# Attention pipeline: new PSUM homes for the value norms and router logits, with the PE and ACT order rearranged around them

A Trainium2 kernel in raw Bass, reviewed for correctness before it was run.

## The reference

~~~python
import numpy as np
import jax
import jax.numpy as jnp
def _softmax(x, axis=-1):
    return jax.nn.softmax(x, axis=axis)
def _gelu(x):
    return jax.nn.gelu(x, approximate=True)
def _silu(x):
    return jax.nn.silu(x)
def _sigmoid(x):
    return jax.nn.sigmoid(x)
def _layernorm(x, axis=-1, eps=1e-05):
    m = jnp.mean(x, axis=axis, keepdims=True)
    v = jnp.var(x, axis=axis, keepdims=True)
    return (x - m) / jnp.sqrt(v + eps)
def _scatter_add(tgt, idx, src, axis=0):
    return tgt.at[idx].add(src)
def _segment_sum(src, seg, n):
    return jax.ops.segment_sum(src, seg, n)
kernel_name = 'mk_flamingo_gated_d1_seqx_r4_52eeda'
def setup_inputs(seed: int=0):
    np.random.seed(seed)
    _w = jnp.asarray
    def _rec_inputs():
        import jax
        import jax.numpy as jnp
        _rk = jax.random.key(seed)
        x = -0.0003929 + 0.9999 * jax.random.normal(jax.random.fold_in(_rk, 1), (16, 256, 256), jnp.float32)
        _lenS = 256 - jax.random.randint(jax.random.fold_in(_rk, 7), (16,), 0, max(1, 256 // 4) + 1, jnp.int32)
        _lenS2 = 256 - jax.random.randint(jax.random.fold_in(_rk, 8), (16,), 0, max(1, 256 // 4) + 1, jnp.int32)
        _ctx_768P = jax.random.normal(jax.random.fold_in(_rk, 11), (16, 16, 192), jnp.float32)
        _ctx_768c = jax.random.dirichlet(jax.random.fold_in(_rk, 511), 0.3 * jnp.ones((16,), jnp.float32), (16, 256))
        _ctx_768t = jnp.einsum('bsk,bkd->bsd', _ctx_768c, _ctx_768P)
        _ctx_768t = _ctx_768t * jax.lax.rsqrt(jnp.mean(jnp.square(_ctx_768t)) + 1e-12) * 0.953939
        ctx_768 = -7.36909e-05 + 0.999899 * (_ctx_768t + 0.3 * jax.random.normal(jax.random.fold_in(_rk, 611), (16, 256, 192), jnp.float32))
        _g = jax.random.normal(jax.random.fold_in(_rk, 9001), (2, 1), jnp.float32)
        _g = jnp.sign(_g) * jnp.maximum(jnp.abs(_g), 1.0) + (_g == 0) * 1.0
        g_xattn = _g[0]
        g_ffn = _g[1]
        return (x, ctx_768, g_xattn, g_ffn)
    x, ctx_768, g_xattn, g_ffn = _rec_inputs()
    def _L0_xattn_setup():
        import jax, jax.numpy as jnp
        import numpy as np
        EPS = 1e-08
        key = jax.random.key(seed)
        kv, kt, k1, k2, k3, k4 = jax.random.split(key, 6)
        B, S = (16, 256)
        VD, TD, H = (256, 192, 128)
        visual_features = jax.random.normal(kv, (B, S, VD), dtype=jnp.float32)
        text_features = jax.random.normal(kt, (B, S, TD), dtype=jnp.float32)
        Wv = jax.random.normal(k1, (H, VD), dtype=jnp.float32) * (1.0 / np.sqrt(VD))
        bv = jax.random.normal(k2, (H,), dtype=jnp.float32) * 0.01
        Wt = jax.random.normal(k3, (H, TD), dtype=jnp.float32) * (1.0 / np.sqrt(TD))
        bt = jax.random.normal(k4, (H,), dtype=jnp.float32) * 0.01
        return {'visual_features': visual_features, 'text_features': text_features, 'Wv': Wv, 'bv': bv, 'Wt': Wt, 'bt': bt}
    _L0_xattn_all = _L0_xattn_setup()
    _L0_xattn_in = {k: v for k, v in _L0_xattn_all.items() if k in ('Wv', 'bv', 'Wt', 'bt')}
    del _L0_xattn_all
    def _L0_ffn_setup():
        import jax, jax.numpy as jnp
        import numpy as np
        B, S, D = (4, 1024, 256)
        H = 1024
        RH = 256
        E = 16
        K = 2
        NS = 1
        def _swiglu(x, w1, w2, w3):
            return jax.nn.silu(x @ w1) * (x @ w2) @ w3
        key = jax.random.key(seed)
        ks = jax.random.split(key, 9)
        s = 0.02
        return {'x': jax.random.normal(ks[0], (B, S, D), dtype=jnp.float32), 'router_w': jax.random.normal(ks[1], (D, E), dtype=jnp.float32) * s, 'expert_bias': jnp.zeros((E,), dtype=jnp.float32), 'shared_w1': jax.random.normal(ks[2], (NS, D, H), dtype=jnp.float32) * s, 'shared_w2': jax.random.normal(ks[3], (NS, D, H), dtype=jnp.float32) * s, 'shared_w3': jax.random.normal(ks[4], (NS, H, D), dtype=jnp.float32) * s, 'routed_w1': jax.random.normal(ks[5], (E, D, RH), dtype=jnp.float32) * s, 'routed_w2': jax.random.normal(ks[6], (E, D, RH), dtype=jnp.float32) * s, 'routed_w3': jax.random.normal(ks[7], (E, RH, D), dtype=jnp.float32) * s}
    _L0_ffn_all = _L0_ffn_setup()
    _L0_ffn_in = {k: v for k, v in _L0_ffn_all.items() if k in ('router_w', 'expert_bias', 'shared_w1', 'shared_w2', 'shared_w3', 'routed_w1', 'routed_w2', 'routed_w3')}
    del _L0_ffn_all
    return {'x': x, 'ctx_768': ctx_768, 'g_xattn': g_xattn, 'g_ffn': g_ffn, 'L0_xattn_Wv': _L0_xattn_in['Wv'], 'L0_xattn_bv': _L0_xattn_in['bv'], 'L0_xattn_Wt': _L0_xattn_in['Wt'], 'L0_xattn_bt': _L0_xattn_in['bt'], 'L0_ffn_router_w': _L0_ffn_in['router_w'], 'L0_ffn_expert_bias': _L0_ffn_in['expert_bias'], 'L0_ffn_shared_w1': _L0_ffn_in['shared_w1'], 'L0_ffn_shared_w2': _L0_ffn_in['shared_w2'], 'L0_ffn_shared_w3': _L0_ffn_in['shared_w3'], 'L0_ffn_routed_w1': _L0_ffn_in['routed_w1'], 'L0_ffn_routed_w2': _L0_ffn_in['routed_w2'], 'L0_ffn_routed_w3': _L0_ffn_in['routed_w3']}
def reference(x, ctx_768, g_xattn, g_ffn, L0_xattn_Wv, L0_xattn_bv, L0_xattn_Wt, L0_xattn_bt, L0_ffn_router_w, L0_ffn_expert_bias, L0_ffn_shared_w1, L0_ffn_shared_w2, L0_ffn_shared_w3, L0_ffn_routed_w1, L0_ffn_routed_w2, L0_ffn_routed_w3):
    import jax
    import jax.numpy as jnp
    def _L0_xattn_ref(visual_features, text_features, Wv, bv, Wt, bt):
        import jax, jax.numpy as jnp
        import numpy as np
        EPS = 1e-08
        v = jnp.einsum('bsd,hd->bsh', visual_features, Wv) + bv
        t = jnp.einsum('bsd,hd->bsh', text_features, Wt) + bt
        dots = jnp.einsum('bih,bjh->bij', v, t)
        vn = jnp.linalg.norm(v, axis=-1)
        tn = jnp.linalg.norm(t, axis=-1)
        denom = jnp.maximum(vn[:, :, None] * tn[:, None, :], EPS)
        return dots / denom
    def _L0_ffn_ref(x, router_w, expert_bias, shared_w1, shared_w2, shared_w3, routed_w1, routed_w2, routed_w3):
        import jax, jax.numpy as jnp
        import numpy as np
        B, S, D = (4, 1024, 256)
        H = 1024
        RH = 256
        E = 16
        K = 2
        NS = 1
        def _swiglu(x, w1, w2, w3):
            return jax.nn.silu(x @ w1) * (x @ w2) @ w3
        shared_out = jnp.sum(jax.vmap(lambda w1, w2, w3: _swiglu(x, w1, w2, w3))(shared_w1, shared_w2, shared_w3), axis=0)
        scores = jax.nn.sigmoid(x @ router_w)
        sel_scores = scores + expert_bias
        _, top_idx = jax.lax.top_k(sel_scores, K)
        top_scores = jnp.take_along_axis(scores, top_idx, axis=-1)
        gates = jnp.sum(jax.nn.one_hot(top_idx, E, dtype=scores.dtype) * top_scores[..., None], axis=-2)
        xf = x.reshape(-1, D)
        gf = gates.reshape(-1, E).T
        def body(acc, ws):
            w1, w2, w3, g = ws
            return (acc + _swiglu(xf, w1, w2, w3) * g[:, None], None)
        routed_out, _ = jax.lax.scan(body, jnp.zeros_like(xf), (routed_w1, routed_w2, routed_w3, gf))
        return shared_out + routed_out.reshape(x.shape)
    x = x + jnp.tanh(g_xattn[0]) * _L0_xattn_ref(_layernorm(x, axis=-1), ctx_768, L0_xattn_Wv, L0_xattn_bv, L0_xattn_Wt, L0_xattn_bt)
    x = x + jnp.tanh(g_ffn[0]) * _L0_ffn_ref(_layernorm(x, axis=-1), L0_ffn_router_w, L0_ffn_expert_bias, L0_ffn_shared_w1, L0_ffn_shared_w2, L0_ffn_shared_w3, L0_ffn_routed_w1, L0_ffn_routed_w2, L0_ffn_routed_w3)
    return x
_drawn_inputs = setup_inputs
def setup_inputs(seed=0):
    import zlib
    import numpy as np
    out = dict(_drawn_inputs(seed))
    spreads = {'L0_ffn_expert_bias': (0.0, 0.548)}
    factors = {'L0_xattn_bv': 8.0,
     'L0_xattn_bt': 45.38,
     'L0_ffn_router_w': 6.001,
     'L0_ffn_routed_w1': 4.494,
     'L0_ffn_routed_w2': 4.444,
     'L0_ffn_routed_w3': 4.441,
     'L0_ffn_shared_w1': 3.619,
     'L0_ffn_shared_w2': 3.582,
     'L0_ffn_shared_w3': 3.586}
    for name, (base, spread) in spreads.items():
        noise = np.random.default_rng([zlib.crc32(name.encode()), seed]).standard_normal(out[name].shape)
        drawn = base * np.exp(spread * noise) if base else spread * noise
        out[name] = jnp.asarray(drawn.astype(out[name].dtype))
    for name, factor in factors.items():
        out[name] = (out[name] * factor).astype(out[name].dtype)
    return out
~~~

## The kernel before

This version passed the check below.

Parts that the change does not touch are left out, as marked.

~~~python
import concourse.bass as bass
from concourse import mybir
from contextlib import ExitStack
P = 128
def flamingo_block(nc, x, x_t, ctx_t, g_xattn, g_ffn, wv_t, bv, wt_t, bt, router_w, expert_bias,
                   shared_w1, shared_w2, shared_w3, routed_w1, routed_w2, routed_w3, out):
    F32, F16, I32, U32 = mybir.dt.float32, mybir.dt.float16, mybir.dt.int32, mybir.dt.uint32
    ALU = mybir.AluOpType
    ACT = mybir.ActivationFunctionType
    AX = mybir.AxisListType
    ds = bass.ds
    B, S, D = x.shape
    TOK = B * S
    NT = TOK // P
    CW = 512
    TPC = CW // P
    NC = TOK // CW
    KD = D // P
    TD = ctx_t.shape[0]
    KT = TD // 2
    H = wv_t.shape[1]
    E = router_w.shape[1]
    SH = shared_w1.shape[2]
    J = SH // P
    RH = routed_w1.shape[2]
    PARTS = 2
    PR = P // PARTS
    NRUN = -(-((2 * TOK + E * (PR - 1)) // PR) // PARTS)
    NRUN += NRUN % 2
    NBLK = -(-NRUN // 8) * 8
    NW = NBLK // 4
    WE = 2 * KD * RH + (RH // P) * D
    WH = WE // 2
    W3E = 2 * KD * RH
    WSH = 2 * KD * SH + J * D
    W3S = 2 * KD * SH
    WSCALE = 64.0
    LN_EPS = 1e-5
    INV_EPS = 1e8
    TINY = 1e-30
    x_tiles = x.rearrange("b s d -> (b s) d").rearrange("(t p) d -> p t d", p=P)
    out_tiles = out.rearrange("b s d -> (b s) d").rearrange("(t p) d -> p t d", p=P)
    xrow = nc.dram_tensor("xrow", (TOK, D), F32, kind="Internal").ap()
    xtd = nc.dram_tensor("xtd", (NC * P, 2 * KD * CW), F16, kind="Internal").ap()
    slot_token = nc.dram_tensor("slot_token", (P * NBLK, 1), I32, kind="Internal").ap()
    yrow = nc.dram_tensor("yrow", (NRUN * P, D), F32, kind="Internal").ap()
    xrow_tiles = xrow.rearrange("(t p) d -> p t d", p=P)
    ctx = ExitStack()
    with ctx:
        def sb(name, shape, dt):
            return ctx.enter_context(nc.sbuf_tensor(name, shape, dt))
        def sem(name):
            return ctx.enter_context(nc.semaphore(name))
        X = sb("X", [P, NT, D], F32)
        WR = sb("WR", [P, E * 2 * WE], F16)
        WS = sb("WS", [P, 2, WSH], F16)
        XTC = sb("XTC", [P, 2, 2, KD, CW], F16)
        GS = sb("GS", [P, 2, 2, CW], F16)
        SIL = sb("SIL", [P, 2, CW], F32)
        G = sb("G", [P, 2, CW], F32)
        STAGE = sb("STAGE", [P, 2, WE], F32)
        ROWS = sb("ROWS", [P, 8, D], F32)
        XG = ROWS[:, 0:4, :]
        YS = ROWS[:, 4:8, :]
        YG = ROWS[:, :, :].rearrange("p (t k) d -> p t k d", k=2)
        XTB = sb("XTB", [P, 4, 2, KD, P], F16)
        GT = sb("GT", [P, 2, 2, RH // P, P], F16)
# ... lines 68 to 74 left out
        LTS = sb("LTS", [P, P], F32)
# ... lines 76 to 116 left out
        SHST = arena([WSH])
        TT = arena([TOK])
        SQT = arena([2, CW])
        XT01 = arena([2 * KD, CW])
        VT = arena([CW])
        SQV = arena([CW])
        M = arena([TPC, D])
        SLOT = 2 * WE
        arena_at[0] = E * SLOT - 2 * 2 * TOK
        CTX_FROM = -(-arena_at[0] // SLOT)
        CTX = arena([2, TOK])
        rows_f = ROWS[:, :, :].rearrange("p a b -> p (a b)").rearrange("p (s k n) -> p s k n", s=2, k=KD)
        XT = [XT01[:, 0:KD, :], XT01[:, KD:2 * KD, :], rows_f[:, 0], rows_f[:, 1], SIL[:, :, :], G[:, :, :]]
        SDROW = GS[:, :, :, :].rearrange("p a b n -> p (a b n)").bitcast(F32)
        BVR = GT[:, :, :, :, :].rearrange("p a b k n -> p (a b k n)").bitcast(F32)[:, 0:H]
# ... lines 132 to 135 left out
        XHL = stage_f[:, TPC * D + KD * CW:TPC * D + 2 * KD * CW].bitcast(F16)\
# ... lines 137 to 141 left out
        SCS = arena([NT, E])
        SEL = arena([NT, E])
        EQ = arena([NT, E])
        RE = arena([NT, E])
        OH0 = arena([NT, E])
        OH1 = arena([NT, E])
        OHS = arena([NT, E])
        INCA = arena([NT // 2 + NT, E])
        INCB = arena([NT // 2 + NT, E])
        PA = arena([NT, E])
        PB = arena([NT, E])
        UNDER = -(-arena_at[0] // SLOT)
# ... lines 154 to 156 left out
        CUT_ORDER = [(e - 1, raw_slot(e)) for e in range(CTX_FROM, E)] + [(E - 1, STAGE[:, 0, :])]
        EARLY = len(CUT_ORDER) - 1
        CUT_ORDER += [(e - 1, raw_slot(e)) for e in range(UNDER + 1, CTX_FROM - 1)] + [(CTX_FROM - 2, STAGE[:, 1, :])]
        LATE = len(CUT_ORDER)
        CUT_ORDER += [(e - 1, raw_slot(e)) for e in range(1, UNDER)] + [(UNDER - 1, STAGE[:, 0, :])]
        assert sorted(e for e, _ in CUT_ORDER) == list(range(E))
        OH = [OH0, OH1]
# ... lines 164 to 177 left out
        bank = [ctx.enter_context(nc.psum_tensor(f"bank{i}", [P, CW], F32)) for i in range(8)]
        HIDDEN = ((bank[2], bank[5]), (bank[0], bank[1]))
        SHARED_ROWS = (bank[3], bank[4])
        XB = (bank[2], bank[5])
        GB = (bank[3], bank[6])
        YB = (bank[4], bank[7])
        GATED = ((GS[:, 0, 0, :], GS[:, 0, 1, :]), (GS[:, 1, 0, :], GS[:, 1, 1, :]),
# ... lines 185 to 222 left out
        n_mm = sem("n_mm")
        vn_sq = sem("vn_sq")
        rv_own = sem("rv_own")
        rv_ready = sem("rv_ready")
        m_ready = sem("m_ready")
        dot = sem("dot")
        added = sem("added")
        cos_done = sem("cos_done")
        s2 = sem("s2")
        s2_aggr = sem("s2_aggr")
# ... lines 233 to 242 left out
        lt_mm = sem("lt_mm")
        lt_out = sem("lt_out")
        st_rows = sem("st_rows")
        st_xt = sem("st_xt")
# ... lines 247 to 271 left out
        odd_w3 = sem("odd_w3")
        xg = [sem(f"xg{i}") for i in range(4)]
        b_tx = sem("b_tx")
        b_xhi = sem("b_xhi")
        b_xlo = sem("b_xlo")
        b_h = sem("b_h")
        b_sil = sem("b_sil")
        b_g = sem("b_g")
        b_tg = sem("b_tg")
        b_ghi = sem("b_ghi")
        b_glo = sem("b_glo")
        b_y = sem("b_y")
        b_yev = sem("b_yev")
        st_y = [sem(f"st_y{i}") for i in range(4)]
        yg = [sem(f"yg{i}") for i in range(4)]
        cmb = sem("cmb")
        st_out = sem("st_out")
        NSMALL = 3 * 16
        CTX_PARTS = (0, CW, 2 * CW, 4 * CW, 6 * CW, 8 * CW)
        WP = WSH // NC
        LAST = NC - 1
        HW = CW // 2
        NORM_TILES = ((0, NT // 4), (NT // 4, NT))
        FILL = 8
        NCA = NC // 2
        NSA = NCA * J
        POOL_FROM, POOL_TO = 2, J + 1
        def blocks_in_slot(u):
            return (NRUN - u + 3) // 4
        EX = 4
        NSE = NSA + EX
        def based(c):
            return c + 1 if c < NCA else c + 2
        CUTS = [0] * (J + 5) + [2, 1] * 10 + [1] * 2 + [0]
        assert len(CUTS) == NSE and sum(CUTS) == 2 * E
        FIRST, LEFT = NSE + 4, NC * J - 1 - (NSE + 4)
        TILES = {FIRST + q: (q + 1) * NT // LEFT - q * NT // LEFT for q in range(LEFT)}
        assert sum(TILES.values()) == NT
        def odd_half(w, b):
            e = (w >> (4 * (b % 4 + 2))) & (E - 1)
            return WR[:, :].rearrange("p (e h n) -> p e h n", e=E, h=2)[:, ds(e, 1), :, :]\
                .rearrange("p a h n -> p (a h) n")
        block = ctx.enter_context(nc.Block())
        @block.sync
        def _(sp):
            sp.dma_start(wt[:, :, :], wt_t.rearrange("(k p) h -> p k h", p=KT)).then_inc(ld_text, 16)
            sp.dma_start(btc[:, :], bt.rearrange("(p o) -> p o", o=1)).then_inc(ld_text, 16)
            xt_k = x_t.rearrange("(k p) n -> p k n", p=P)
            def load_xt(c):
# ... lines 321 to 410 left out
        def _(pool):
            pool.memset(rw[:, :, :], 0.0).then_inc(rw_pad, 1)
            pool.memset(ident[:, :], 0.0).then_inc(c_mem, 1)
            pool.memset(before[:, :], 1.0).then_inc(c_mem, 1)
            pool.memset(ones[:, :], 1.0)
            pool.memset(zero_idx[:, :], 0)
            pool.iota(tokid[:, :], pattern=[[P, NT]], base=0, channel_multiplier=1)
# ... lines 418 to 439 left out
            def add_attention(c):
                for u in range(2):
                    pool.wait_ge(cos_done, c * 2 + (u + 1))
                    xs = X[:, ds(c * TPC + 2 * u, 2), :]
                    pool.tensor_tensor(xs, xs, M[:, 2 * u:2 * u + 2, :], ALU.add).then_inc(added, 1)
# ... lines 445 to 463 left out
            def scatter(t):
                u = t // 4 % 2
                if t >= 8 and t % 4 == 0:
                    pool.wait_ge(scat[u], t // 8 * (8 * 16))
                for k in range(2):
                    pool.indirect_dma_start(out=slot_token, in_=tokid[:, t:t + 1], in_offset=None,
                                            out_offset=bass.IndirectOffsetOnAxis(
                                                ap=sloti[:, k, t:t + 1].bitcast(U32), axis=0))\
# ... lines 472 to 479 left out
            def fetch(b):
                u = b % 4
                if b >= 4:
                    pool.wait_ge(b_tx, b - 3)
                pool.indirect_dma_start(out=XG[:, u, :], out_offset=None, in_=xrow,
                                        in_offset=bass.IndirectOffsetOnAxis(
                                            ap=idx[:, b:b + 1].bitcast(U32), axis=0)).then_inc(xg[u], 16)
# ... lines 487 to 491 left out
            def bring(t):
# ... lines 493 to 495 left out
                for k in range(2):
                    pool.indirect_dma_start(out=YG[:, u, k, :], out_offset=None, in_=yrow,
                                            in_offset=bass.IndirectOffsetOnAxis(
                                                ap=posi[:, k, t:t + 1].bitcast(U32), axis=0))\
# ... lines 500 to 503 left out
        def _(act):
# ... lines 505 to 513 left out
            act.activation(tg[:, :], gates_in[:, :], ACT.Tanh).then_inc(tanh_done, 1)
            act.preload_act_table(ACT.Sqrt)
            act.wait_ge(ld_text, 32)
            def text(c):
# ... lines 518 to 520 left out
                if c >= 2:
                    act.wait_ge(t_norm, c - 1)
                act.activation(SQT[:, u, :], bank[u][:, :], ACT.Square, bias=btc[:, :]).then_inc(t_sq, 1)
            def deviation1(i):
                tiles = slice(*NORM_TILES[i])
                act.wait_ge(ve1_ready, i + 1)
                act.activation(tmp1[:, tiles], var1[:, tiles], ACT.Sqrt).then_inc(sd1_ready, 1)
            def deviation_rows(i):
                act.wait_ge(sd_t, i + 1)
                for b, at, n in (((3, 0, 2 * P),), ((3, 2 * P, 2 * P), (4, 4 * P, 4 * P)))[i]:
                    last = act.activation(SDROW[0:TPC, at:at + n], bank[b][0:TPC, at % CW:at % CW + n], ACT.Copy)
                last.then_inc(sdrow_ready, 1)
            def lead_v(c, first=False):
                act.wait_ge(v_mm, c + 1)
                if not first:
                    act.wait_ge(n_mm, c)
                act.activation(SQV, bank[5][:, :], ACT.Square).then_inc(v_sqr, 1)
                if not first:
                    act.wait_ge(dot, c * 2)
                act.activation(VT, bank[5][:, :], ACT.Copy, scale=tg[:, 0:1]).then_inc(v_sq, 1)
            def lead_norm(c, first=False):
                act.wait_ge(n_mm, c + 1)
                if not first:
                    act.wait_ge(rv_ready, c)
                act.activation(vn[:, :], bank[2][:, 0:TPC], ACT.Sqrt).then_inc(vn_sq, 1)
            def scales(c, first=False):
                act.wait_ge(rv_ready, c + 1)
                act.wait_ge(rb, c + 1)
                for u in range(2):
                    if not first:
                        act.wait_ge(added, c * 2 + (u - 1))
                    for i in range(2):
                        last = act.activation(M[:, 2 * u + i, :], bank[6][:, u * D:(u + 1) * D], ACT.Copy,
                                              scale=rv[:, 2 * u + i:2 * u + i + 1])
                    last.then_inc(m_ready, 1)
            def lag(c, first=False):
                for u in range(2):
                    act.wait_ge(t2, c * 2 + (u + 1))
                    if u == 0 and not first:
                        act.wait_ge(lt_mm, c)
                        act.wait_ge(hl2, c)
                        act.wait_ge(st_xt, c * 16)
                    half = bank[3 + u][:, :].rearrange("p (k n) -> p k n", k=KD)
                    act.activation(X2T[:, :, u * D:(u + 1) * D], half, ACT.Copy).then_inc(x2f, 1)
                    act.activation(XHL[:, 0, :, u * D:(u + 1) * D], half, ACT.Copy).then_inc(x2t, 1)
            def logits(c, at, first=False):
                act.wait_ge(lt_mm, c + 1)
                if not first:
                    act.wait_ge(r_mm, c)
                act.activation(LTS[:, :], at, ACT.Copy).then_inc(lt_out, 1)
            def weights_hi(c):
                act.activation(WS[:, 0, ds(c * WP, WP)], SHST[:, ds(c * WP, WP)], ACT.Copy, scale=WSCALE)\
                    .then_inc(ws_hi, 1)
            def deviation(c):
                act.wait_ge(ve2_ready, c + 1)
                act.activation(sd2[:, :], ve2[:, :], ACT.Sqrt).then_inc(sd2_ready, 1)
            text(0)
            text(1)
            text(2)
            text(3)
            deviation1(0)
            text(4)
            text(5)
            act.wait_ge(sdrow_zero, 1)
            deviation_rows(0)
            text(6)
            lead_v(0, True)
            text(7)
            act.wait_ge(t_norm, NC)
            act.activation(tn[:, :], bank[2][:, 0:NT], ACT.Sqrt).then_inc(t_sqrt, 1)
            lead_norm(0, True)
            scales(0, True)
            deviation1(1)
            lead_v(1)
            deviation_rows(1)
            lead_norm(1)
            deviation(0)
            scales(1)
            lag(0, True)
            act.wait_ge(ld_shared, 48)
            weights_hi(0)
            weights_hi(1)
            lead_v(2)
            logits(0, bank[1][:, 0:P], True)
            lead_norm(2)
            deviation(1)
            weights_hi(2)
            with act.Fori(2, LAST) as c:
                scales(c)
                lag(c - 1)
                lead_v(c + 1)
                logits(c - 1, bank[1][:, 0:P])
                lead_norm(c + 1)
                deviation(c)
                weights_hi(c + 1)
            scales(LAST)
            lag(LAST - 1)
            def silu(n, j, first=False):
                a = j % 2
                act.wait_ge(s_h, n + 1)
                if not first:
                    act.wait_ge(s_g, n - 1)
                act.activation(SIL[:, a, :], HIDDEN[a][0][:, :], ACT.Silu, scale=1.0 / WSCALE).then_inc(s_sil, 1)
            def hidden_hi(n, j):
                a = j % 2
                act.wait_ge(s_g, n + 1)
                if n >= 3:
                    act.wait_ge(s_y, n - 2)
                act.activation(GATED[n % 3][0], G[:, a, :], ACT.Copy).then_inc(s_ghi, 1)
            def routed_hi(m, h):
                e, raw = CUT_ORDER[m]
                if h == 0:
                    act.wait_ge(ld_raw[m], 48)
                    if m >= 1:
                        act.wait_ge(w_lo, 2 * m - 1)
                act.activation(WR[:, e * SLOT + h * WH:e * SLOT + (h + 1) * WH], raw[:, h * WH:(h + 1) * WH],
                               ACT.Copy, scale=WSCALE).then_inc(w_hi, 1)
            act.preload_act_table(ACT.Silu)
            silu(0, 0, True)
            act.preload_act_table(ACT.Sqrt)
            deviation(LAST)
            act.preload_act_table(ACT.Silu)
            logits(LAST - 1, bank[6][:, 0:P])
            silu(1, 1, True)
            hidden_hi(0, 0)
            hidden_hi(1, 1)
            lag(LAST)
            silu(2, 2)
            logits(LAST, bank[6][:, P:2 * P])
            hidden_hi(2, 2)
            silu(3, 3)
# ... lines 652 to 669 left out
            def x_hi(b):
# ... lines 671 to 673 left out
                act.activation(XTB[:, b % 4, 0], XB[b % 2][:, 0:KD * P].rearrange("p (k n) -> p k n", k=KD), ACT.Copy)\
                    .then_inc(b_xhi, 1)
            def r_silu(b, u, first=False):
                act.wait_ge(b_h, b + 1)
                if not first:
                    act.wait_ge(b_g, b - 1)
                act.activation(SIL[:, u, 0:RH], bank[u][:, 0:RH], ACT.Silu, scale=1.0 / WSCALE).then_inc(b_sil, 1)
            def g_hi(b, u, first=False):
                act.wait_ge(b_tg, b + 1)
                if not first:
                    act.wait_ge(b_y, b - 1)
                act.activation(GT[:, u, 0], GB[u][:, 0:RH].rearrange("p (k n) -> p k n", k=RH // P), ACT.Copy)\
                    .then_inc(b_ghi, 1)
            def odd_second(b, w, first=False):
                if not first:
                    act.wait_ge(b_y, b - 1)
                act.activation(W3[:, b % 2], odd_half(w, b)[:, :, W3E:WE], ACT.Copy).then_inc(odd_w3, 1)
# ... lines 691 to 726 left out
        def _(dve):
# ... lines 728 to 737 left out
            def variances(i):
                tiles = slice(*NORM_TILES[i])
                dve.tensor_tensor(gsum[:, tiles], st[:, tiles, 1], st[:, tiles, 4], ALU.subtract)
                link1(dve.tensor_tensor(var1[:, tiles], st[:, tiles, 2], st[:, tiles, 5], ALU.add))
                dve.tensor_scalar(gsum[:, tiles], gsum[:, tiles], 0.5, None, ALU.mult)
                link1(dve.tensor_scalar(var1[:, tiles], var1[:, tiles], 1.0 / D, LN_EPS, ALU.mult, ALU.add))
                link1(dve.tensor_tensor(rstd1[:, tiles], gsum[:, tiles], gsum[:, tiles], ALU.mult))
                dve.tensor_tensor(var1[:, tiles], var1[:, tiles], rstd1[:, tiles], ALU.add).then_inc(ve1_ready, 1)
            def inverse_deviations(i):
                tiles = slice(*NORM_TILES[i])
                dve.wait_ge(sd1_ready, i + 1)
                link1(dve.reciprocal(rstd1[:, tiles], tmp1[:, tiles]))
                dve.tensor_scalar(clip1[:, tiles], rstd1[:, tiles], INV_EPS, None, ALU.mult).then_inc(clip1_ready, 1)
            def inverse_norm(c, first=False):
                dve.wait_ge(vn_sq, c + 1)
                if not first:
                    dve.wait_ge(m_ready, c * 2)
                dve.tensor_scalar(vn[:, :], vn[:, :], TINY, None, ALU.max).then_inc(rv_own, 1)
                dve.wait_ge(rv_own, c + 1)
                dve.reciprocal(rv[:, :], vn[:, :]).then_inc(rv_ready, 1)
            def attend(c):
                for u in range(2):
                    dve.wait_ge(dot, c * 2 + (u + 1))
                    dve.wait_ge(m_ready, c * 2 + (u + 1))
                    for i in range(2):
                        last = dve.scalar_tensor_tensor(out=M[:, 2 * u + i, :], in0=M[:, 2 * u + i, :],
                                                        scalar=clip1[:, ds(c * TPC + (2 * u + i), 1)],
                                                        in1=bank[u][:, i * D:(i + 1) * D],
                                                        op0=ALU.min, op1=ALU.mult)
                    last.then_inc(cos_done, 1)
            def statistics2(c):
                for u in range(2):
# ... lines 770 to 775 left out
            def deviations2(c):
# ... lines 777 to 781 left out
                dve.wait_ge(s2_aggr, c + 1)
                dve.tensor_scalar(ve2[:, :], mv2[:, :, 1], LN_EPS, None, ALU.add).then_inc(ve2_ready, 1)
            def normalise2(c, first=False):
                dve.wait_ge(sd2_ready, c + 1)
                dve.reciprocal(rs2[:, :], sd2[:, :]).then_inc(s2_rs, 1)
                dve.wait_ge(s2_rs, c + 1)
                if not first:
                    dve.wait_ge(t2, c * 2)
                    dve.wait_ge(st_rows, c * 16)
# ... lines 791 to 802 left out
            dve.wait_ge(tanh_done, 1)
            dve.tensor_scalar(tgs[:, :], tg[:, 1:2], 1.0 / WSCALE, None, ALU.mult).then_inc(tgs_done, 1)
            dve.wait_ge(cs_mm, 1)
            for k in range(KD):
# ... lines 807 to 850 left out
            PADT = NT // 2
            PADE = E // 2
# ... lines 853 to 915 left out
            def block_experts(ends):
# ... lines 917 to 919 left out
                link(dve.tensor_reduce(bef[:, :], ended[:, :, :], AX.X, ALU.add))
                dve.tensor_scalar(bef[:, :], bef[:, :], float(E - 1), None, ALU.min).then_inc(bef_ready, 1)
            def block_words():
                dve.wait_ge(word_mm, 1)
                dve.tensor_copy(blk_word[:, :], bank[6][0:1, 0:PARTS * NW]).then_inc(routed_ok, 1)
            def add_shared(c, combined=None, steps=J):
                dve.wait_ge(s_y, c * J + steps)
                if combined is not None:
# ... lines 928 to 933 left out
            def add_routed(t, slot, count, chunks):
# ... lines 935 to 937 left out
                for k in range(2):
                    if k == 1:
                        dve.wait_ge(cmb, t * 2 + 1)
                    dve.scalar_tensor_tensor(out=xs, in0=YG[:, slot, k, :], scalar=gate[:, k, ds(t, 1)],
                                             in1=xs, op0=ALU.mult, op1=ALU.add).then_inc(cmb, 1)
            def gate_hidden(n, j, first=False, pool=None):
                a = j % 2
                dve.wait_ge(s_sil, n + 1)
# ... lines 946 to 1023 left out
            def x_lo(b):
                dve.wait_ge(b_xhi, b + 1)
                dve.tensor_tensor(XTB[:, b % 4, 1], XB[b % 2][:, 0:KD * P].rearrange("p (k n) -> p k n", k=KD),
                                  XTB[:, b % 4, 0], ALU.subtract).then_inc(b_xlo, 1)
            def gated(b, u, first=False):
                dve.wait_ge(b_sil, b + 1)
                if not first:
                    dve.wait_ge(b_tg, b - 1)
                dve.scalar_tensor_tensor(out=G[:, u, 0:RH], in0=bank[u][:, RH:2 * RH], scalar=1.0 / WSCALE,
# ... lines 1033 to 1037 left out
            def rows(b):
# ... lines 1039 to 1042 left out
                dve.tensor_copy(YS[:, u, :], YB[b % 2][:, 0:D]).then_inc(b_yev, 1)
            def odd_first(b, w, first=False):
                if not first:
                    dve.wait_ge(b_h, b - 1)
                dve.tensor_copy(W12[:, b % 2], odd_half(w, b)[:, :, 0:W3E]).then_inc(odd_w12, 1)
# ... lines 1048 to 1109 left out
        def _(pe):
            pe.wait_ge(c_ready, 1)
            for i in range(FILL):
                pe.matmul(bank[7][:, 0:P], ident[:, :], ones[:, :], start=True, stop=True)
            pe.wait_ge(ld_text, 32)
            def t_norms(c):
                u = c % 2
                pe.wait_ge(t_sq, c + 1)
                for k in range(TPC):
                    last = pe.matmul(bank[2][:, c * TPC + k:c * TPC + k + 1], SQT[:, u, k * P:(k + 1) * P],
                                     ones[:, 0:1], start=True, stop=True)
                last.then_inc(t_norm, 1)
            def text(c):
# ... lines 1123 to 1133 left out
            def column_sums():
                for k in range(KD):
                    last = pe.matmul(bank[6][:, 0:H], ones[:, :], wv[:, k, :], start=(k == 0), stop=(k == KD - 1))
                last.then_inc(cs_mm, 1)
            def deviation_rows(i):
# ... lines 1139 to 1142 left out
                last.then_inc(sd_t, 1)
            def values(c, first=False):
                pe.wait_ge(ld_xt[c], 16)
                if first:
                    pe.wait_ge(wv_ready, 1)
                    pe.wait_ge(bv4_ready, 1)
                else:
                    pe.wait_ge(v_sq, c)
                for k in range(KD):
                    pe.matmul(bank[5][:, :], wv[:, k, :], XT[c % 6][:, k, :], start=(k == 0), stop=False,
                              skip_group_check=True)
                pe.wait_ge(sdrow_ready, 1 if c < 2 else 2)
                for i in range(TPC):
                    last = pe.matmul(bank[5][:, i * P:(i + 1) * P], BV4[:, i, :], SDROW[:, c * P:(c + 1) * P],
                                     start=False, stop=(i == TPC - 1), skip_group_check=True)
                last.then_inc(v_mm, 1)
            def row_norms(c, first=False):
                if first:
                    pe.wait_ge(rt_ready, 1)
                else:
                    pe.wait_ge(m_ready, c * 2)
                for i in range(TPC):
                    last = pe.matmul(bank[6][:, i * P:(i + 1) * P], rt[:, ds(c * TPC + i, 1)].to_broadcast([P, P]),
                                     ident[:, :], start=True, stop=True)
                last.then_inc(rb, 1)
            def v_norms(c, first=False):
                pe.wait_ge(v_sqr, c + 1)
                pe.wait_ge(t_sqrt, 1) if first else pe.wait_ge(vn_sq, c)
                for k in range(TPC):
                    last = pe.matmul(bank[2][:, k:k + 1], SQV[:, k * P:(k + 1) * P], ones[:, 0:1],
                                     start=True, stop=True)
                last.then_inc(n_mm, 1)
            def dots(c, first=False, logits=None):
                pe.wait_ge(v_sq, c + 1)
                for u in range(2):
                    if not first:
                        pe.wait_ge(cos_done, c * 2 + (u - 1))
                    if u == 1 and logits is not None:
                        pe.wait_ge(lt_out, logits + 1)
                    for i in range(2):
                        last = pe.matmul(bank[u][:, i * D:(i + 1) * D], VT[:, (2 * u + i) * P:(2 * u + i + 1) * P],
                                         TT[:, ds(c * CW + u * S, S)], start=True, stop=True)
                    last.then_inc(dot, 1)
            def transpose2(c):
                pe.wait_ge(xl2, c + 1)
                for u in range(2):
                    if c == 0:
                        pe.wait_ge(sdrow_ready, 2)
                    else:
                        pe.wait_ge(x2t, c * 2 + (u - 1))
                    for k in range(KD):
                        for i in range(2):
                            last = pe.transpose(bank[3 + u][:, k * D + i * P:k * D + (i + 1) * P],
                                                XL2[:, 2 * u + i, k * P:(k + 1) * P], ident[:, :])
                    last.then_inc(t2, 1)
            def router(c, at):
                pe.wait_ge(x2f, c * 2 + 2)
                for k in range(KD):
                    for i in range(TPC):
                        last = pe.matmul(at[32 * i:32 * i + 32, :], rw[:, k, :], X2T[:, k, i * P:(i + 1) * P],
                                         start=(k == 0), stop=(k == KD - 1), tile_position=(0, 32 * i))
                last.then_inc(lt_mm, 1)
            def router_rows(c):
                pe.wait_ge(lt_out, c + 1)
                pe.matmul(bank[7][:, ds(c * (TPC * E), TPC * E)], LTS[:, :],
                          ident[:, :].rearrange("p (i s) -> p i s", s=32)[:, :, 0:E],
                          start=True, stop=True).then_inc(r_mm, 1)
            text(0)
            text(1)
            pe.wait_ge(ld_small, NSMALL)
            column_sums()
            text(2)
            text(3)
            text(4)
            text(5)
            deviation_rows(0)
            text(6)
            values(0, True)
            text(7)
            t_norms(LAST)
            dots(0, True)
            v_norms(0, True)
            row_norms(0, True)
            values(1)
            deviation_rows(1)
            row_norms(1)
            v_norms(1)
            dots(1)
            values(2)
            transpose2(0)
            pe.wait_ge(cos_done, 4)
            router(0, bank[1][:, 0:P])
            row_norms(2)
            v_norms(2)
            for c in range(2, LAST):
                router_rows(c - 2)
                dots(c, logits=c - 2)
                transpose2(c - 1)
                values(c + 1)
                pe.wait_ge(cos_done, c * 2 + 2)
                router(c - 1, bank[1][:, 0:P])
                row_norms(c + 1)
                v_norms(c + 1)
            dots(LAST, logits=LAST - 2)
            router_rows(LAST - 2)
            transpose2(LAST - 1)
            def ranks():
                pe.wait_ge(ohs_ready, 1)
                pe.matmul(bank[6][:, :], before[:, :], OHS.rearrange("p a b -> p (a b)"), start=True, stop=True)\
                    .then_inc(rank, 1)
                pe.wait_ge(sig, 1)
                pe.matmul(bank[7][:, :], ones[:, :], OHS.rearrange("p a b -> p (a b)"), start=True, stop=True)\
                    .then_inc(rank, 1)
            def words():
                pe.wait_ge(bef_ready, 1)
                for s in range(PARTS):
                    last = pe.matmul(bank[6][0:1, s * NW:(s + 1) * NW], bef[0:NBLK, s:s + 1], pack[0:NBLK, :],
                                     start=True, stop=True)
                last.then_inc(word_mm, 1)
            def hidden(n, u, j, first=False, load=None, products=(0, 1)):
                a = j % 2
                if load is not None:
                    pe.wait_ge(ld_xtc[u], load)
                if not first:
                    pe.wait_ge(s_g, n - 1)
                for w in products:
                    acc = HIDDEN[a][w]
                    for k in range(KD):
                        at = (w * KD + k) * SH + j * P
                        for m, (wx, xx) in enumerate(((0, 0), (0, 1), (1, 0))):
                            last = pe.matmul(acc[:, :], WS[:, wx, at:at + P], XTC[:, u, xx, k, :],
                                             start=(k == 0 and m == 0), stop=(k == KD - 1 and m == 2))
                if 1 in products:
                    last.then_inc(s_h, 1)
            def shared_rows(n, j, evacuated=None, half=None):
                a = j % 2
                if isinstance(n, int) and POOL_FROM <= n < POOL_TO:
                    pe.wait_ge(s_glo0, n + 1 - POOL_FROM)
                elif isinstance(n, int) and n < POOL_FROM:
                    pe.wait_ge(s_glo, n + 1)
                else:
                    pe.wait_ge(s_glo, n + (1 - (POOL_TO - POOL_FROM) + (half or 0)))
                if evacuated is not None:
                    pe.wait_ge(s_base, evacuated)
                at = W3S + j * D
                for i in range(TPC) if half is None else (2 * half, 2 * half + 1):
                    acc = SHARED_ROWS[i // 2][:, (i % 2) * D:(i % 2 + 1) * D]
                    for m, (gx, wx) in enumerate(((0, 0), (0, 1), (1, 0))):
                        last = pe.matmul(acc, GATED[n % 3][gx][:, i * P:(i + 1) * P], WS[:, wx, at:at + D],
                                         start=(n in (NSE, n - j) and m == 0 and i % 2 == 0),
                                         stop=((j == J - 1 or n == NSE - 1) and m == 2),
                                         skip_group_check=True)
                last.then_inc(s_y, 1)
            def late_rows(n):
                shared_rows(n, n % J, based(n // J - 1) if n % J == 0 and n > 0 else None)
            def steps(start, end, with_routing=False):
                for n in range(start, end):
                    c, j = n // J, n % J
                    hidden(n, c % 2, j, load=(c // 2 * 16 + 16) if j == 0 else None)
                    late_rows(n - 2)
                    if with_routing and n == 7:
                        ranks()
                    if with_routing and n == 13:
                        words()
            pe.wait_ge(ws_lo, NC)
            pe.wait_ge(v_sq, NC)
            pe.wait_ge(vn_sq, NC)
            hidden(0, 0, 0, first=True, load=16)
            pe.wait_ge(m_ready, 2 * NC)
            router(LAST - 1, bank[6][:, 0:P])
            pe.wait_ge(cos_done, 2 * NC)
            hidden(1, 0, 1, first=True)
            hidden(2, 0, 2)
            router_rows(LAST - 1)
            transpose2(LAST)
            hidden(3, 0, 3)
            router(LAST, bank[6][:, P:2 * P])
            pe.wait_ge(x2t, 2 * NC)
            late_rows(0)
# ... lines 1322 to 1325 left out
            LAST_WORD = (NRUN - 1) // 4 * 4 - 2
# ... lines 1327 to 1340 left out
            def block_hidden(b, e):
# ... lines 1342 to 1346 left out
                for k in range(KD):
# ... lines 1348 to 1350 left out
                    for m, (xx, w) in enumerate(((0, hi), (0, lo), (1, hi))):
                        for s in range(PARTS):
                            part = slice(s * PR, (s + 1) * PR)
                            last = pe.matmul(bank[u][part, :], XTB[:, b % 4, xx, k, part], w[s],
                                             start=(k == 0 and m == 0), stop=(k == KD - 1 and m == 2),
                                             tile_position=(0, s * PR))
                last.then_inc(b_h, 1)
# ... lines 1358 to 1364 left out
            def block_rows(b, e):
# ... lines 1366 to 1370 left out
                for k in range(RH // P):
# ... lines 1372 to 1374 left out
                    for m, (gx, w) in enumerate(((0, hi), (0, lo), (1, hi))):
                        for s in range(PARTS):
                            part = slice(s * PR, (s + 1) * PR)
                            last = pe.matmul(YB[u][part, 0:D], GT[:, u, gx, k, part], w[s],
                                             start=(k == 0 and m == 0), stop=(k == RH // P - 1 and m == 2),
                                             tile_position=(0, s * PR))
                last.then_inc(b_y, 1)
# ... lines 1382 to 1413 left out
_INS = ["x", "x_t", "ctx_t", "g_xattn", "g_ffn", "wv_t", "bv", "wt_t", "bt", "router_w", "expert_bias",
        "shared_w1", "shared_w2", "shared_w3", "routed_w1", "routed_w2", "routed_w3"]
def kernel(x, ctx_768, g_xattn, g_ffn, L0_xattn_Wv, L0_xattn_bv, L0_xattn_Wt, L0_xattn_bt, L0_ffn_router_w,
# ... lines 1417 to 1429 left out
    for name, a in zip(_INS, given):
        a = np.ascontiguousarray(a)
        arrays[f"in_{name}"] = a
        args.append(nc.dram_tensor(f"in_{name}", a.shape, mybir.dt.from_np(a.dtype), kind="ExternalInput").ap())
    args.append(nc.dram_tensor("out", tuple(x.shape), mybir.dt.float32, kind="ExternalOutput").ap())
# ... lines 1435 to 1438 left out
~~~

## The change

The change takes the router's transposed logits out of bank 1, so that a chunk's attention dot products no longer share a bank with them. The logits move to columns 128 to 255 of bank 2. The per-chunk value norms leave bank 2 for four columns of bank 7 that, of the router rows, only the last chunk's will claim. With that coupling gone, PE issues the dots and the next chunk's values first in each trip and the router last. ACT evacuates the next values before the lagging transposes, and takes the norm's square root before the logits.

~~~diff
--- before.py
+++ after.py
@@ -292,8 +292,10 @@
         LAST = NC - 1
         HW = CW // 2
         NORM_TILES = ((0, NT // 4), (NT // 4, NT))
         FILL = 8
+        ROUTED = bank[2][:, P:2 * P]
+        VNORMS = bank[7][:, LAST * (TPC * E):LAST * (TPC * E) + TPC]
         NCA = NC // 2
         NSA = NCA * J
         POOL_FROM, POOL_TO = 2, J + 1
         def blocks_in_slot(u):
@@ -541,9 +543,9 @@
             def lead_norm(c, first=False):
                 act.wait_ge(n_mm, c + 1)
                 if not first:
                     act.wait_ge(rv_ready, c)
-                act.activation(vn[:, :], bank[2][:, 0:TPC], ACT.Sqrt).then_inc(vn_sq, 1)
+                act.activation(vn[:, :], VNORMS, ACT.Sqrt).then_inc(vn_sq, 1)
             def scales(c, first=False):
                 act.wait_ge(rv_ready, c + 1)
                 act.wait_ge(rb, c + 1)
                 for u in range(2):
@@ -595,23 +597,23 @@
             deviation_rows(1)
             lead_norm(1)
             deviation(0)
             scales(1)
+            lead_v(2)
             lag(0, True)
+            lead_norm(2)
+            logits(0, ROUTED, True)
             act.wait_ge(ld_shared, 48)
             weights_hi(0)
             weights_hi(1)
-            lead_v(2)
-            logits(0, bank[1][:, 0:P], True)
-            lead_norm(2)
             deviation(1)
             weights_hi(2)
             with act.Fori(2, LAST) as c:
                 scales(c)
+                lead_v(c + 1)
                 lag(c - 1)
-                lead_v(c + 1)
-                logits(c - 1, bank[1][:, 0:P])
                 lead_norm(c + 1)
+                logits(c - 1, ROUTED)
                 deviation(c)
                 weights_hi(c + 1)
             scales(LAST)
             lag(LAST - 1)
@@ -1168,18 +1170,16 @@
             def v_norms(c, first=False):
                 pe.wait_ge(v_sqr, c + 1)
                 pe.wait_ge(t_sqrt, 1) if first else pe.wait_ge(vn_sq, c)
                 for k in range(TPC):
-                    last = pe.matmul(bank[2][:, k:k + 1], SQV[:, k * P:(k + 1) * P], ones[:, 0:1],
+                    last = pe.matmul(VNORMS[:, k:k + 1], SQV[:, k * P:(k + 1) * P], ones[:, 0:1],
                                      start=True, stop=True)
                 last.then_inc(n_mm, 1)
-            def dots(c, first=False, logits=None):
+            def dots(c, first=False):
                 pe.wait_ge(v_sq, c + 1)
                 for u in range(2):
                     if not first:
                         pe.wait_ge(cos_done, c * 2 + (u - 1))
-                    if u == 1 and logits is not None:
-                        pe.wait_ge(lt_out, logits + 1)
                     for i in range(2):
                         last = pe.matmul(bank[u][:, i * D:(i + 1) * D], VT[:, (2 * u + i) * P:(2 * u + i + 1) * P],
                                          TT[:, ds(c * CW + u * S, S)], start=True, stop=True)
                     last.then_inc(dot, 1)
@@ -1196,8 +1196,10 @@
                                                 XL2[:, 2 * u + i, k * P:(k + 1) * P], ident[:, :])
                     last.then_inc(t2, 1)
             def router(c, at):
                 pe.wait_ge(x2f, c * 2 + 2)
+                if not isinstance(c, int) or 0 < c < LAST - 1:
+                    pe.wait_ge(lt_out, c)
                 for k in range(KD):
                     for i in range(TPC):
                         last = pe.matmul(at[32 * i:32 * i + 32, :], rw[:, k, :], X2T[:, k, i * P:(i + 1) * P],
                                          start=(k == 0), stop=(k == KD - 1), tile_position=(0, 32 * i))
@@ -1229,22 +1231,22 @@
             v_norms(1)
             dots(1)
             values(2)
             transpose2(0)
-            pe.wait_ge(cos_done, 4)
-            router(0, bank[1][:, 0:P])
             row_norms(2)
             v_norms(2)
+            router(0, ROUTED)
             for c in range(2, LAST):
+                dots(c)
+                values(c + 1)
+                pe.wait_ge(vn_sq, c + 1)
                 router_rows(c - 2)
-                dots(c, logits=c - 2)
                 transpose2(c - 1)
-                values(c + 1)
-                pe.wait_ge(cos_done, c * 2 + 2)
-                router(c - 1, bank[1][:, 0:P])
                 row_norms(c + 1)
                 v_norms(c + 1)
-            dots(LAST, logits=LAST - 2)
+                router(c - 1, ROUTED)
+            dots(LAST)
+            pe.wait_ge(vn_sq, NC)
             router_rows(LAST - 2)
             transpose2(LAST - 1)
             def ranks():
                 pe.wait_ge(ohs_ready, 1)
~~~

## The check

The check is the build for the chip, then a run in the instruction-level simulator with its race detector on. The run must end, and the outputs must be finite and agree with the reference within bounds. The ways it can end:

A. it passes
B. a data race: two accesses to the same memory (SBUF, PSUM or DRAM) that nothing orders, a PSUM bank conflict among them
C. a semaphore race: a wait that different increments can meet, or an increment or clear that is not ordered with a wait and can change what the wait sees
D. deadlock or hang: instructions wait on each other for ever, whether the build finds the cycle, the simulator stops, or the run times out
E. NaN or inf turns up in an output or on the way
F. wrong values: finite, but they differ from the reference by more than the check allows
G. a read of memory that was never written or still holds another tile's data, or an access out of bounds
H. the build refuses the kernel: no space, an operand or instruction that the hardware rules do not allow, or a check of the builder such as low-precision accumulation
I. the chip stops the program with an error

## The review, before the run

Sizes: `NC` = 8, `LAST` = 7, `TPC` = 4, `E` = 16. `VNORMS` is bank 7 columns 448 to 451 and `ROUTED` is bank 2 columns 128 to 255.

**Bank 7.** PE writes it in `v_norms` and `router_rows`; ACT reads it in `lead_norm`. The Trainium skill's PSUM page makes two engines on one bank and quadrant a collision even at disjoint columns, so every `router_rows` must follow the pending norm read.
- Trip c runs `pe.wait_ge(vn_sq, c + 1)` before `router_rows(c - 2)`. That count means `lead_norm(c)` has finished, and `v_norms(c)` was the last norm write.
- `v_norms(c + 1)` itself waits for `vn_sq` at c + 1.
- After the loop, `pe.wait_ge(vn_sq, NC)` needs 8. `lead_norm` runs for 0, 1, 2 and then 3 to 7, which gives 8.
- Loop and tail rows for chunks 0 to 6 end at column 447. Chunk 7's rows overwrite the norms long after their last read.
- Each of these matmuls is a complete start/stop group. The start flag clears written-bits, not data, so earlier rows survive.

**Bank 2.**
- The text norms are read before `t_sqrt`, which `v_norms(0, True)` still awaits. `router(0, ROUTED)` comes later on PE.
- `router(c)` for c = 1 to 5 waits `lt_out` >= c, so `logits(c - 1)` has been read.
- `hidden(0)` reuses bank 2. Ahead of it, `router_rows(LAST - 2)` waits `lt_out` >= 6, which is the read of `logits(5)`, the last one from `ROUTED`.
- The router's four column tiles start in separate quadrants, and no other start falls between k = 0 and k = 1. All 128 partitions are written.

**Banks 0 and 1.** They now hold only dots during the loop. `cos_done` at 2c-1 and 2c protects their reuse, so dropping the `lt_out` wait is sound. `hidden(1)` still follows `cos_done` at 2·NC.

**Orderings lost with the removed `cos_done` wait.**
- `row_norms(c + 1)` keeps `m_ready` >= 2c+2.
- `transpose2(c - 1)` still follows `dots(c)` and `router_rows(c - 2)`, as before.
- `values(c + 1)` keeps `v_sq` >= c+1 for bank 5 and has `ld_xt` and `sdrow_ready` of its own.

**ACT buffers.** `lead_v(c + 1)` before `lag(c - 1)` writes `SQV` after `n_mm` >= c+1 and `VT` after `dot` >= 2c+2. `vn` keeps `rv_ready`. `X2T` keeps `lt_mm` and `hl2`; `LTS` keeps `r_mm`.

**Deadlock, trip c.**
- `scales(c)` needs `row_norms(c)`, from the previous PE trip.
- `lead_v(c + 1)` needs `dots(c)` and `values(c + 1)`, now first on PE. These need `attend(c - 1)` and `lead_v(c)`.
- `attend(c - 1)` must precede `lag(c - 1)` through the data itself, so moving the lag later closes no cycle through DVE.
- `lag(c - 1)` needs `transpose2(c - 1)`. PE reaches it after `lead_norm(c)` and `logits(c - 2)`, both from the earlier ACT trip.
- `lead_norm(c + 1)` needs `v_norms(c + 1)`, which now precedes the router. `logits(c - 1)` then needs `router(c - 1)`, whose `x2f` >= 2c comes from that same lag.

In the prologue, `lead_norm(2)` and `logits(0)` now precede `weights_hi(0)`. They need from DVE only `attend(0)`, `inverse_norm(1)` and `normalise2(0)`, which `scales(1)` and `lag(0)` already required. A DVE stall on `ws_hi` cannot block them.

**Build and numerics.** Slicing an access pattern again is already done by `at[32 * i:32 * i + 32, :]`. PE's loop index is a Python int, so the `isinstance` test gives the intended waits. The arithmetic is unchanged.

**Least trusted.** The SP queue is not shown. If `load_xt(6)` or `load_xt(7)` sat behind a store that needs the low half of chunk 4 or 5 respectively, the earlier `values` would hang. Slots 0 and 1 free at the first two `v_mm` counts, so such a late load would be odd.

Chances: A 0.91, B 0.03, C 0.005, D 0.03, E 0.003, F 0.012, G 0.003, H 0.005, I 0.002.

Forecast: A.

## The result

The version passed the check. It also gave the right result on a Trainium2 chip.

## An earlier try

An earlier version of this change failed with a data race:

~~~text
PsumBankConflict: PSUM bank conflict (core 0): PE WRITE(bank2) and the earlier Activation READ(bank2) both use PSUM bank 2, partitions 0-31, and nothing orders them: the earlier instruction is Activation instruction #51 and engine PE is only synchronized with Activation instructions through #49. Two engines may not access one 2048-byte PSUM bank within the same 32-partition quadrant at the same time, reads included and whether or not their bytes overlap (here partitions 0-127 on Activation and 0-31 on PE): the bank is one single-ported RAM per partition and the hardware does not arbitrate. On trn2 the NEFF runs to completion and NRT reports TRAINIUM_NC_ERROR_TYPE_PSUM_COLLISION (NRT_EXEC_COMPLETED_WITH_ERR, code 1004), a colliding read can return corrupted data and a colliding Activation or DVE write is mostly dropped; measured for every pairing of a PE write, an Activation read or write and a DVE read or write in one block, clean across quadrants and across banks. Order the two with a semaphore wait, or put them on different banks. (neuron-cc's scheduler fences such pairs, in a pass concourse does not run; Tile serializes the accesses to each PSUM bank.)
[cut]
~~~

From that version to this one:

~~~diff
--- before.py
+++ after.py
@@ -288,18 +288,19 @@
         st_out = sem("st_out")
         NSMALL = 3 * 16
         CTX_PARTS = (0, CW, 2 * CW, 4 * CW, 6 * CW, 8 * CW)
         WP = WSH // NC
         LAST = NC - 1
         HW = CW // 2
         NORM_TILES = ((0, NT // 4), (NT // 4, NT))
         FILL = 8
         ROUTED = bank[2][:, P:2 * P]
+        VNORMS = bank[7][:, LAST * (TPC * E):LAST * (TPC * E) + TPC]
         NCA = NC // 2
         NSA = NCA * J
         POOL_FROM, POOL_TO = 2, J + 1
         def blocks_in_slot(u):
             return (NRUN - u + 3) // 4
         EX = 4
         NSE = NSA + EX
         def based(c):
             return c + 1 if c < NCA else c + 2
@@ -537,19 +538,19 @@
                     act.wait_ge(n_mm, c)
                 act.activation(SQV, bank[5][:, :], ACT.Square).then_inc(v_sqr, 1)
                 if not first:
                     act.wait_ge(dot, c * 2)
                 act.activation(VT, bank[5][:, :], ACT.Copy, scale=tg[:, 0:1]).then_inc(v_sq, 1)
             def lead_norm(c, first=False):
                 act.wait_ge(n_mm, c + 1)
                 if not first:
                     act.wait_ge(rv_ready, c)
-                act.activation(vn[:, :], bank[2][:, 0:TPC], ACT.Sqrt).then_inc(vn_sq, 1)
+                act.activation(vn[:, :], VNORMS, ACT.Sqrt).then_inc(vn_sq, 1)
             def scales(c, first=False):
                 act.wait_ge(rv_ready, c + 1)
                 act.wait_ge(rb, c + 1)
                 for u in range(2):
                     if not first:
                         act.wait_ge(added, c * 2 + (u - 1))
                     for i in range(2):
                         last = act.activation(M[:, 2 * u + i, :], bank[6][:, u * D:(u + 1) * D], ACT.Copy,
                                               scale=rv[:, 2 * u + i:2 * u + i + 1])
@@ -1164,19 +1165,19 @@
                     pe.wait_ge(m_ready, c * 2)
                 for i in range(TPC):
                     last = pe.matmul(bank[6][:, i * P:(i + 1) * P], rt[:, ds(c * TPC + i, 1)].to_broadcast([P, P]),
                                      ident[:, :], start=True, stop=True)
                 last.then_inc(rb, 1)
             def v_norms(c, first=False):
                 pe.wait_ge(v_sqr, c + 1)
                 pe.wait_ge(t_sqrt, 1) if first else pe.wait_ge(vn_sq, c)
                 for k in range(TPC):
-                    last = pe.matmul(bank[2][:, k:k + 1], SQV[:, k * P:(k + 1) * P], ones[:, 0:1],
+                    last = pe.matmul(VNORMS[:, k:k + 1], SQV[:, k * P:(k + 1) * P], ones[:, 0:1],
                                      start=True, stop=True)
                 last.then_inc(n_mm, 1)
             def dots(c, first=False):
                 pe.wait_ge(v_sq, c + 1)
                 for u in range(2):
                     if not first:
                         pe.wait_ge(cos_done, c * 2 + (u - 1))
                     for i in range(2):
                         last = pe.matmul(bank[u][:, i * D:(i + 1) * D], VT[:, (2 * u + i) * P:(2 * u + i + 1) * P],
@@ -1231,24 +1232,26 @@
             dots(1)
             values(2)
             transpose2(0)
             row_norms(2)
             v_norms(2)
             router(0, ROUTED)
             for c in range(2, LAST):
                 dots(c)
                 values(c + 1)
+                pe.wait_ge(vn_sq, c + 1)
                 router_rows(c - 2)
                 transpose2(c - 1)
                 row_norms(c + 1)
                 v_norms(c + 1)
                 router(c - 1, ROUTED)
             dots(LAST)
+            pe.wait_ge(vn_sq, NC)
             router_rows(LAST - 2)
             transpose2(LAST - 1)
             def ranks():
                 pe.wait_ge(ohs_ready, 1)
                 pe.matmul(bank[6][:, :], before[:, :], OHS.rearrange("p a b -> p (a b)"), start=True, stop=True)\
                     .then_inc(rank, 1)
                 pe.wait_ge(sig, 1)
                 pe.matmul(bank[7][:, :], ones[:, :], OHS.rearrange("p a b -> p (a b)"), start=True, stop=True)\
                     .then_inc(rank, 1)
~~~

## Which parts matter

Each of these was run through the same check:

- the change without its part at lines 545 to 600 (from `act.activation(vn[:, :], bank[2][:, 0:TPC], ACT.Sqrt).then_inc(vn_sq, `) of the kernel before: deadlocked ("DeadlockException: Deadlock detected! / simulate(): machine quiescent with 5 timeline(s) still parked — deadlock: /   core 0 I-1211: parked on SemWait { wait: SyncWait { sync_type: semaphore, id: 153, ant_name: Some("rv_ready"), wait_mode: sem_ge_reg, wait_value: None, wait_reg: Some("Activation_tmp_1208") }, receive_overhead_ns: 4 }")

## Why

**Bank 2, where the earlier try failed.** That try already had `ROUTED` in bank 2, but kept the norms in `bank[2][:, 0:TPC]`. PE issued `v_norms(c + 1)` and then `router(c - 1, ROUTED)`, and the router's waits were on `x2f` and `lt_out` only. Neither covers `lead_norm`'s read of the norms just written.

The tool text fits this pair. The write on partitions 0-31 is the shape of the router's first column tile, `at[32 * i:32 * i + 32, :]`. The read on 0-127 is the shape of the norm read. PE was synchronized through #49 and the read was #51. In `lag`, the last `x2f` increment is followed by one more copy into `XHL`, and `lead_norm` comes next, which is a distance of two if waits are not numbered. The different columns did not help, because the conflict is per bank and quadrant.

This version reads and writes the norms at `VNORMS`, in bank 7. ACT's remaining bank 2 reads in this phase are the text norms and the logits. The first is closed by `pe.wait_ge(t_sqrt, 1)`, which PE passes before `router(0, ROUTED)`. The second is closed by `pe.wait_ge(lt_out, c)` in `router` for chunks 1 to 5. `hidden(0)` reuses bank 2 after `router_rows(LAST - 2)` has waited for `lt_out` 6. That wait also seems to be covered already: in trip c, `router_rows(c - 2)` has waited on PE for `lt_out` c - 1, the same count that `router(c - 1)` then asks for (not run without it).

**Bank 7, the new home.** PE writes norms and router rows there, and ACT reads the norms. `pe.wait_ge(vn_sq, c + 1)` puts the read in `lead_norm(c)` before `router_rows(c - 2)`. After the loop, `pe.wait_ge(vn_sq, NC)` needs 8, and `lead_norm` runs for chunks 0 to 7.

These two waits came with the fix, but the code seems to cover the same pair twice. `router_rows(c - 2)` waits for `lt_out` c - 1, and ACT issues `logits(c - 2)` after `lead_norm(c)`, in the prologue as well as in the loop. Without the `vn_sq` waits the version might still pass (not run). If ACT took the logits before the norm, they would be the order that remains.

Asking for `c + 2` instead would hang. `lead_norm(c + 1)` needs `v_norms(c + 1)`, which PE issues after that wait (not run).

**Columns of bank 7.** Router rows for chunks 0 to 6 end at column 447, and the norms use 448 to 451. Of the router rows, only chunk 7's take those columns. Each norm and router-row group there is a single start/stop matmul, so none of them is an open sum that could lose its written-bits.

**Banks 0 and 1.** The logits have left bank 1 during the loop, so the `lt_out` wait inside `dots` has no read left to protect. `cos_done` at 2c - 1 and 2c still orders the dots after `attend(c - 1)`.

**The run with a part left out.** Lines 545 to 600 hold the new norm read and the inserted `lead_v(2)`, `lead_norm(2)` and `logits(0, ROUTED, True)`. The deletion of the old copies lies at 603 to 605, so that run had no such calls. Only `lead_norm` 0 and 1 then precede the loop. `scales(c)`, first in the loop, needs `rv_ready` 3 at c = 2, while DVE's `inverse_norm` needs `vn_sq` 3. The next `lead_norm` stands later on ACT, behind that wait. The reported park on a register-valued `rv_ready` wait agrees. The run shows that the calls are needed; it tests neither their order nor the bank move.

**Not settled.** DVE's loop order and SP's load order are left out. Their part in the absence of deadlock rests on the passing run.

## On a chip

The version also gave the right result on a Trainium2 chip, so nothing is open for that run. A run that raised no error would alone be weaker evidence than the ordering: the Trainium skill's PSUM page says a colliding read near the edge of the overlap can return wrong data without the error being raised.

## The review in hindsight

The forecast was right. The step that decided it was "every `router_rows` must follow the pending norm read", taken from the rule that disjoint columns of one bank still collide, and then closed with `pe.wait_ge(vn_sq, c + 1)` and the count of 8 after the loop. The same rule is what the earlier try broke in bank 2, and the review listed bank 2's remaining ACT reads and found a wait for each.

One thing is thinner than it could be. The bank 7 argument rests wholly on the `vn_sq` waits. ACT issues `lead_norm(c)` before `logits(c - 2)`, so the `lt_out` wait inside `router_rows(c - 2)` already orders the same pair. Seeing that would have shown that the new waits look redundant under the new ACT order, and that the bank move looks like the essential part of the repair (not run).

The deadlock walk named the holders of the main waits in trip c, and the review stated that the SP queue was out of view. It argued DVE through data dependences; DVE's full loop order was not shown either, and the review did not say so.

## What to carry to other kernels

When a result moves to another PSUM bank or an engine's order changes, list every engine's reads and writes of that bank by quadrant and name the wait that orders each pair. Free columns are not enough: the earlier try put two results in different columns of bank 2 and raced. Check that a semaphore wait reaches the particular read at risk, since a wait on the reader's engine may stop a couple of instructions short. When calls are moved within a prologue, count each semaphore up to the first loop trip, because missing lead calls can leave the loop waiting for itself.
